# A change to a kernel

A Trainium2 kernel in Tile for eight cores. Each change is traced through the code before it is run; then its result is given, and at the end why.

## The inputs

From the reference program:

~~~python
kernel_name = 'mk_macaron_d1_jaxref_r4_38c966'
~~~

The reference program's inputs, by name, type and shape, before any split over the cores:

~~~text
L0_attn_x: bfloat16 [4, 512, 512]
L0_attn_w_in: bfloat16 [2560, 512]
L0_attn_w_out: bfloat16 [512, 512]
L0_ffn_switch_w: bfloat16 [8, 262144]
L0_ffn_switch_b: bfloat16 [8]
L0_ffn_w1: bfloat16 [8, 32, 32]
L0_ffn_b1: bfloat16 [8, 32]
L0_ffn_w2: bfloat16 [8, 32, 32]
L0_ffn_b2: bfloat16 [8, 32]
L0_ffn_w3: bfloat16 [512, 512]
L0_ffn_b3: bfloat16 [512]
~~~

## The kernel

This version passes the check below.

~~~python
import ml_dtypes
import numpy as np
import concourse.bass as bass
from concourse import mybir
from concourse.libnrt import (
    TRN2_NUM_CORES_PER_NODE as NODE,
    PhysicalAddress,
    get_dma_mask_from_physical,
    logical_to_physical_core_id,
)
BF = mybir.dt.bfloat16
F32 = mybir.dt.float32
U32 = mybir.dt.uint32
I32 = mybir.dt.int32
OP = mybir.AluOpType
AF = mybir.ActivationFunctionType
AX = mybir.AxisListType
GROUPS = [list(range(8))]
LN_EPS = 1e-5
RMS_EPS = 1.1920928955078125e-07
def input_shard_spec():
    return {}
def _constants():
    p = np.arange(128)
    ident = np.eye(128)
    same = (p[:, None] % 32 == p[None, :] % 32)
    spread = np.stack([same & (p[:, None] // 32 == c) for c in range(4)], 1).astype(np.float32)
    diag = (p[:, None] % 32 == np.arange(32)[None, :]).astype(np.float32)
    heads = np.zeros((128, 4, 16))
    for j in range(4):
        heads[p, j, 4 * j + p // 32] = 1.0
    cb = np.concatenate(
        [ident, 2 * ident, diag, heads.reshape(128, 64), spread.reshape(128, 512)], 1
    ).astype(ml_dtypes.bfloat16)
    headsT = heads.transpose(2, 1, 0).reshape(16, 512).astype(ml_dtypes.bfloat16)
    batch = (p[:, None] // 32 == np.arange(4)[None, :]).astype(np.float32)
    odd = np.broadcast_to(np.array([[0.0, 1.0]]), (128, 2))
    cf = np.concatenate([ident, batch, odd], 1).astype(np.float32)
    return cb, headsT, cf
def kernel(tc, ins, outs):
    ET = mybir.EngineType
    with tc.manual_schedule(engines={ET.PE, ET.DVE, ET.Activation, ET.SP, ET.Pool}):
        _body(tc, ins, outs)
def _body(tc, ins, outs):
    ET = mybir.EngineType
    nc = tc.nc
    x = ins["L0_attn_x"]
    w_in, w_out = ins["L0_attn_w_in"], ins["L0_attn_w_out"]
    sw, sb = ins["L0_ffn_switch_w"], ins["L0_ffn_switch_b"]
    w1, b1 = ins["L0_ffn_w1"], ins["L0_ffn_b1"]
    w2, b2 = ins["L0_ffn_w2"], ins["L0_ffn_b2"]
    w3, b3 = ins["L0_ffn_w3"], ins["L0_ffn_b3"]
    out = outs[0]
    cb_np, headsT_np, cf_np = _constants()
    cb_d = nc.inline_tensor(cb_np, name="c_bf")
    headsT_d = nc.inline_tensor(headsT_np, name="c_headsT")
    cf_d = nc.inline_tensor(cf_np, name="c_f32")
    with tc.sbuf_pool(name="c", bufs=1) as cp, tc.sbuf_pool(name="w", bufs=2) as wp, tc.psum_pool(
        name="ps", bufs=4
    ) as pp, tc.psum_pool(name="acc", bufs=3) as ap_, tc.psum_pool(name="dm", bufs=1) as dp:
        def ps(dt=F32, shape=(128, 512)):
            return pp.tile(list(shape), dt, name="ps", tag="ps")
        def acc():
            return ap_.tile([128, 512], F32, name="acc", tag="acc")
        zb = cp.tile([128, 512], BF, name="zb")
        nc.vector.memset(zb[:], 0.0)
        dum = dp.tile([128, 512], F32, name="dum")
        def keep_warm(n):
            for _ in range(n):
                nc.tensor.matmul(dum[:], zb[:, 0:128], zb[:], start=True, stop=True)
        mhalf = cp.tile([128, 8], F32, name="mhalf")
        nc.gpsimd.memset(mhalf[:], -0.5)
        econst = cp.tile([128, 8], F32, name="econst")
        nc.gpsimd.memset(econst[:], float(np.e))
        warm = cp.tile([128, 1], F32, name="warm")
        nc.gpsimd.tensor_tensor(warm[:], econst[:, 0:1], mhalf[:, 0:1], OP.pow)
        sw3 = sw[:, :].rearrange("e (s d) -> s e d", d=512)
        xs = [cp.tile([128, 2, 256], BF, name="xs%d" % g) for g in range(2)]
        ws = cp.tile([128, 8, 256], BF, name="ws")
        cf = cp.tile([128, 134], F32, name="cf")
        xr = cp.tile([128, 2, 512], BF, name="xr")
        W = cp.tile([128, 2, 8, 512], BF, name="W")
        def after(i, what):
            tc.add_manual_dep(
                i.ins, what.ins.name, mybir.DependencyInfo(mybir.DependencyClass.Sync, mybir.DependencyReason.DATA),
                reason="loads start behind an exchange")
        x_rows = x[:, :, :].rearrange("b s d -> (b s) d")
        for arm in tc.SwitchCoreId([ET.SP, ET.Activation], n=NODE):
            r = arm.logical % 8
            for g, eng in enumerate((nc.sync, nc.scalar)):
                eng.dma_start(
                    out=xs[g][:],
                    in_=x[2 * g : 2 * g + 2, r * 64 : r * 64 + 64, :].rearrange("b s (h d) -> (s h) b d", h=2))
            nc.sync.dma_start(out=cf[:], in_=cf_d[:, :])
            for h, eng in enumerate((nc.sync, nc.scalar)):
                eng.dma_start(
                    out=ws[:, 4 * h : 4 * h + 4],
                    in_=sw3[r * 64 : r * 64 + 64, 4 * h : 4 * h + 4, :].rearrange("s e (h d) -> (s h) e d", h=2))
            nc.sync.dma_start(out=xr[:], in_=x_rows[r * 256 : r * 256 + 256, :].rearrange("(t p) d -> p t d", p=128))
        nc.scalar.preload_act_table(AF.Sqrt)
        half_sp = nc.sync.partition_id() % 2
        pid = nc.vector.partition_id()
        slot = (pid // 2) * 2
        half = pid % 2
        wn = cp.tile([128, 2, 2, 32], BF, name="wn")
        nc.gpsimd.dma_start(out=wn[:, 0], in_=w1[:, :, :].rearrange("(c e) f d -> (e f) c d", c=2))
        nc.gpsimd.dma_start(out=wn[:, 1], in_=w2[:, :, :].rearrange("(c e) f d -> (e f) c d", c=2))
        rows = cp.tile([1, 2568], BF, name="rows")
        for w, b in enumerate((b1, b2)):
            nc.gpsimd.dma_start(
                out=rows[:, w * 1024 : w * 1024 + 1024].rearrange("o (e h f) -> o e h f", e=8, h=4),
                in_=b[None, :, None, :].broadcast_to([1, 8, 4, 32]))
        C = cp.tile([128, 864], BF, name="C")
        nc.gpsimd.dma_start(out=C[:], in_=cb_d[:, :])
        nc.gpsimd.dma_start(out=rows[:, 2048:2560], in_=b3[None, :])
        nc.gpsimd.dma_start(out=rows[:, 2560:2568], in_=sb[None, :])
        headsT = cp.tile([16, 4, 128], BF, name="headsT")
        nc.gpsimd.dma_start(out=headsT[:].rearrange("p a b -> p (a b)"), in_=headsT_d[:, :])
        b3row, sbrow = rows[:, 2048:2560], rows[:, 2560:2568]
        ident, ident2, DG = C[:, 0:128], C[:, 128:256], C[:, 256:288]
        HEADS = C[:, 288:352].rearrange("p (j h) -> p j h", j=4)
        SPREAD = C[:, 352:864].rearrange("p (e m) -> p e m", e=4)
        identf = cf[:, 0:128]
        W1all = cp.tile([128, 8, 4, 32], BF, name="W1all")
        nc.vector.memset(W1all[:], 0.0)
        W2all = cp.tile([128, 8, 32], BF, name="W2all")
        ball = cp.tile([128, 2, 8], F32, name="ball")
        epst = cp.tile([128, 1], F32, name="epst")
        nc.vector.memset(epst[:], LN_EPS)
        ones1 = cp.tile([1, 128], BF, name="ones1")
        nc.vector.memset(ones1[:], 1.0)
        onesf = cp.tile([128, 128], F32, name="onesf")
        nc.vector.memset(onesf[:], 1.0)
        near = [(i, i + 1) for i in range(1, 8)]
        every = [[cp.tile([128, hi - lo, 512], BF, name="every%d_%d" % (t, lo)) for lo, hi in near] for t in range(2)]
        def diag_logits(pst, nm):
            msk = wp.tile([128, 8, 32], F32, name="msk" + nm)
            nc.vector.tensor_tensor(
                msk[:], pst.rearrange("p (e m) -> p e m", e=8), DG[:, None, :].broadcast_to([128, 8, 32]), OP.mult)
            part = wp.tile([128, 8], F32, name="part" + nm)
            nc.vector.reduce_sum(part[:], msk[:], AX.X)
            return part
        class Exchange:
            def __init__(self, dst):
                self.dst = dst
                self.cm = tc.collective(replica_groups=GROUPS, shared_outs=[dst], sems=1)
                self.cc = self.cm.__enter__()
            def send(self, src):
                (recv,) = self.cc.sems
                inc = self.cc.remote_dma_broadcast_einops(self.dst, src, remote_sem=recv, repeat="R p f -> S p R f")
                self.cc.wait_inc(recv, inc, acquire=[self.dst])
                self.cm.__exit__(None, None, None)
        def transpose_token_tile(src, dst, t, ev):
            pt = ps(BF, (128, 4, 128))
            for j in range(4):
                nc.tensor.transpose(pt[:, j, :], src[:, j * 128 : (j + 1) * 128], ident)
            ev(dst[:, t], pt[:])
        def layernorms(srcs, dst, keep, scale, st, nm, fill, then):
            mv = wp.tile([128, 2, 2], F32, name="mv" + nm)
            rs = wp.tile([128, 2], F32, name="rs" + nm)
            nb = wp.tile([128, 1], F32, name="nb" + nm)
            def tail(t):
                nc.vector.bn_aggr(mv[:, t, :], st[:, t, :])
                nc.gpsimd.tensor_tensor(rs[:, t : t + 1], mv[:, t, 1:2], mhalf[:, 0:1], OP.pow)
            nc.vector.bn_stats(st[:, 0, 0:6], srcs[0])
            nc.scalar.activation(keep[:, 0], srcs[0], AF.Copy, scale=scale)
            tail(0)
            nc.vector.bn_stats(st[:, 1, 0:6], srcs[1])
            nc.vector.scalar_tensor_tensor(nb[:], mv[:, 0, 0:1], -1.0, rs[:, 0:1], OP.mult, OP.mult)
            nc.scalar.activation(dst[:, 0], srcs[0], AF.Identity, bias=nb[:], scale=rs[:, 0:1])
            tail(1)
            fill()
            then(0)
            nc.vector.tensor_scalar(dst[:, 1], srcs[1], mv[:, 1, 0:1], rs[:, 1:2], OP.subtract, OP.mult)
            then(1)
            nc.scalar.activation(keep[:, 1], srcs[1], AF.Copy, scale=scale)
        RW = cp.tile([128, 2, 64], BF, name="RW")
        exs = [cp.tile([128, 8], F32, name="ex%d" % i) for i in range(2)]
        never = "max_index over 8 values"
        def ffn(L, xT, fin_acc, nm, ex, early):
            top = wp.tile([128, 8], F32, name="top" + nm)
            idx = wp.tile([128, 8], U32, name="idx" + nm)
            nc.vector.max(top[:], L[:])
            nc.vector.max_index(idx[:], top[:], L[:])
            dl = wp.tile([128, 7], F32, name="dl" + nm)
            nc.vector.tensor_scalar(dl[:], top[:, 1:8], top[:, 0:1], None, OP.subtract)
            nc.gpsimd.tensor_tensor(ex[:, 1:8], econst[:, 1:8], dl[:], OP.pow)
            early()
            def expert(k, engines):
                return nc.values_load(
                    idx[0:1, k : k + 1], engines=engines, min_val=0, max_val=7, skip_runtime_bounds_check_because=never)
            H = wp.tile([128, 2, 2, 512], BF, name="H" + nm)
            z = wp.tile([128, 2, 512], BF, name="z" + nm)
            W2 = wp.tile([128, 2, 32], BF, name="W2" + nm)
            ei, ev = [], [expert(k, [ET.DVE]) for k in range(2)]
            for t in range(2):
                for k in range(2):
                    hp = ps()
                    if t == 0:
                        ei.append(expert(k, [ET.PE, ET.Activation]))
                    nc.tensor.matmul(
                        hp[:], W1all[:, bass.ds(ei[k], 1)].rearrange("p o h f -> p (o h f)"),
                        xT[:, t].rearrange("p j m -> p (j m)"), start=True, stop=True)
                    nc.scalar.activation(H[:, t, k], hp[:], AF.Gelu, bias=ball[:, 0, bass.ds(ei[k], 1)])
            w2 = [W2all[:, bass.ds(e, 1), :].rearrange("p o d -> p (o d)") for e in ev]
            nc.vector.tensor_copy(W2[:, 0], w2[0])
            nc.vector.tensor_scalar(W2[:, 1], w2[1], ex[:, 1:2], None, OP.mult)
            sm = wp.tile([128, 1], F32, name="sm" + nm)
            nc.vector.reduce_sum(sm[:], ex[:], AX.X)
            b2s = wp.tile([128, 1], F32, name="b2s" + nm)
            nc.vector.scalar_tensor_tensor(
                b2s[:], ball[:, 1, bass.ds(ev[1], 1)], ex[:, 1:2], ball[:, 1, bass.ds(ev[0], 1)], OP.mult, OP.add)
            rsm = wp.tile([128, 1], F32, name="rsm" + nm)
            nc.vector.reciprocal(rsm[:], sm[:])
            b2g = wp.tile([128, 1], F32, name="b2g" + nm)
            nc.vector.tensor_tensor(b2g[:], b2s[:], rsm[:], OP.mult)
            xb = wp.tile([128, 2, 512], BF, name="xb" + nm)
            for t in range(2):
                nc.vector.tensor_scalar(xb[:, t], xT[:, t].rearrange("p j m -> p (j m)"), b2g[:], None, OP.add)
            for t in range(2):
                o = ps()
                for k in range(2):
                    for h in range(4):
                        g = slice(32 * h, 32 * h + 32)
                        nc.tensor.matmul(
                            o[g, :], W2[g, k], H[g, t, k], start=(k == 0), stop=(k == 1), tile_position=(32 * h, 32 * h))
                for q in range(2):
                    m = slice(256 * q, 256 * q + 256)
                    nc.vector.scalar_tensor_tensor(
                        z[:, t, m], o[:, m], rsm[:], xb[:, t, m], OP.mult, OP.add)
            for t in range(2):
                for j in range(4):
                    nc.tensor.matmul(fin_acc[t][:], z[:, t, j * 128 : (j + 1) * 128], w3T[:, j, :], start=False, stop=(j == 3))
        ev1 = cp.tile([128, 8, 8], F32, name="ev1")
        ex1 = Exchange(ev1[:])
        keep_warm(15)
        st2 = cp.tile([128, 4, 2, 6], F32, name="st2")
        for b in range(4):
            nc.vector.bn_stats(st2[:, b, 0, :], xs[b // 2][:, b % 2, :])
        nc.vector.stream_shuffle(st2[:, :, 1, :], st2[:, :, 0, :], [p ^ 1 for p in range(32)])
        mvs = cp.tile([128, 4, 2], F32, name="mvs")
        for b in range(4):
            nc.vector.bn_aggr(mvs[:, b, :], st2[:, b].rearrange("p h s -> p (h s)"))
        sds = cp.tile([128, 4], F32, name="sds")
        nc.scalar.activation(sds[:], mvs[:, :, 1], AF.Sqrt, bias=epst[:])
        BSEL = cp.tile([128, 128], F32, name="BSEL")
        nc.vector.tensor_scalar(BSEL[:], onesf[:], cf[:, bass.ds(128 + pid // 2, 1)], None, OP.mult)
        nc.vector.transpose(out=RW[:, 0, 0:32], in_=wn[:, 0, 0, :])
        rss = cp.tile([128, 4], F32, name="rss")
        nc.vector.reciprocal(rss[:], sds[:])
        nbs = cp.tile([128, 1], F32, name="nbs")
        nbs_i = nc.vector.scalar_tensor_tensor(nbs[:], mvs[:, 3, 0:1], -1.0, rss[:, 3:4], OP.mult, OP.mult)
        after(nc.sync.dma_start(out=W[:, 0, 0:4], in_=sw3[bass.ds(half_sp * 256, 128), 0:4, :]), nbs_i)
        xsn = cp.tile([128, 4, 256], BF, name="xsn")
        nc.scalar.activation(xsn[:, 3, :], xs[1][:, 1, :], AF.Identity, bias=nbs[:], scale=rss[:, 3:4])
        for b in range(3):
            nc.vector.tensor_scalar(xsn[:, b, :], xs[b // 2][:, b % 2, :], mvs[:, b, 0:1], rss[:, b : b + 1], OP.subtract, OP.mult)
        nc.vector.transpose(out=RW[:, 0, 32:64], in_=wn[:, 1, 0, :])
        nc.vector.transpose(out=RW[:, 1, 0:32], in_=wn[:, 0, 1, :])
        nc.vector.transpose(out=RW[:, 1, 32:64], in_=wn[:, 1, 1, :])
        lps = ps()
        for dc in range(8):
            for b in range(4):
                nc.tensor.matmul(
                    lps[32 * b : 32 * b + 32, 0:256], xsn[:, b, dc * 32 : dc * 32 + 32], ws[:, :, dc * 32 : dc * 32 + 32],
                    start=(dc == 0), stop=(dc == 7), tile_position=(0, 32 * b))
        wps = ps(F32, (128, 8, 64))
        for e in range(8):
            nc.tensor.matmul(wps[:, e], SPREAD[:, e % 4], RW[:, e // 4, :], start=True, stop=True)
        for h in range(4):
            nc.scalar.copy(W1all[32 * h : 32 * h + 32, :, h, :], wps[32 * h : 32 * h + 32, :, 0:32])
        nc.scalar.copy(W2all[:], wps[:, :, 32:64])
        a1 = [acc(), acc()]
        for t in range(2):
            nc.tensor.matmul(a1[t][:], ident2, xr[:, t], start=True, stop=False)
            nc.tensor.matmul(a1[t][:], ones1[:], b3row, start=False, stop=False)
        bps = ps()
        for e in range(16):
            nc.tensor.matmul(bps[:, e : e + 1], rows[:, e * 128 : e * 128 + 128], ones1[:, 0:1], start=True, stop=True)
        keep_warm(2)
        sto = cp.tile([128, 2, 6], F32, name="sto")
        mvo = cp.tile([128, 2, 2], F32, name="mvo")
        nc.vector.bn_stats(sto[:, 0, :], xr[:, 0, :])
        part1 = diag_logits(lps[:, 0:256], "1")
        ex1.send(part1[:])
        sbpad = cp.tile([1, 8, 8], BF, name="sbpad")
        nc.gpsimd.memset(sbpad[:], 0.0)
        for r in range(0, 8, 2):
            nc.gpsimd.tensor_copy(sbpad[:, r, :], sbrow)
        dz = cp.tile([128, 4, 256], F32, name="dz")
        nc.gpsimd.memset(dz[:], 0.0)
        Tt = cp.tile([128, 4, 4], F32, name="Tt")
        nc.gpsimd.memset(Tt[:], 1e-6)
        tt = cp.tile([128, 4, 3], F32, name="tt")
        two = cp.tile([128, 1], F32, name="two")
        nc.gpsimd.memset(two[:], 2.0)
        for e in exs:
            nc.gpsimd.memset(e[:, 0:1], 1.0)
        lst = [cp.tile([128, 2, 12], F32, name="lst%d" % i) for i in range(2)]
        for i, e in enumerate((4 * LN_EPS, LN_EPS)):
            nc.gpsimd.memset(lst[i][:], 0.0)
            nc.gpsimd.memset(lst[i][:, :, 8:9], 512 * e)
        nc.vector.bn_stats(sto[:, 1, :], xr[:, 1, :])
        for t in range(2):
            nc.vector.bn_aggr(mvo[:, t, :], sto[:, t, :])
        nc.vector.tensor_copy(ball[:], bps[:, 0:16].rearrange("p (w e) -> p w e", w=2))
        sdo = cp.tile([128, 2], F32, name="sdo")
        nc.scalar.activation(sdo[:], mvo[:, :, 1], AF.Sqrt, bias=epst[:])
        rso = cp.tile([128, 2], F32, name="rso")
        nc.vector.reciprocal(rso[:], sdo[:])
        xn = cp.tile([128, 2, 512], BF, name="xn")
        xT = cp.tile([128, 2, 4, 128], BF, name="xTa")
        nc.scalar.preload_act_table_set("gelu_and_others")
        def normalise(t):
            nc.vector.tensor_scalar(xn[:, t], xr[:, t], mvo[:, t, 0:1], rso[:, t : t + 1], OP.subtract, OP.mult)
        normalise(0)
        normalise(1)
        l1 = ps()
        nc.tensor.matmul(l1[:, 64:72], ones1[:], sbrow, start=True, stop=True)
        nc.tensor.matmul(l1[:, 0:64], BSEL[:], ev1[:].rearrange("p r e -> p (r e)"), start=True, stop=True)
        xT_ev = []
        for t in range(2):
            transpose_token_tile(xn[:, t], xT, t, lambda o, i: xT_ev.append((o, i)))
        nc.scalar.copy(*xT_ev[0])
        keep_warm(2)
        L1 = wp.tile([128, 8], F32, name="L1")
        e1_done = nc.vector.reduce_sum(L1[:], l1[:, 0:72].rearrange("p (r e) -> p e r", e=8), AX.X)
        w3T = cp.tile([128, 4, 512], BF, name="w3T")
        after(nc.sync.dma_start_transpose(out=w3T[:], in_=w3[:, :]), e1_done)
        winT = cp.tile([128, 5, 4, 512], BF, name="winT")
        for n in (3, 1, 2, 0, 4):
            after(nc.sync.dma_start_transpose(out=winT[:, n], in_=w_in[n * 512 : (n + 1) * 512, :]), e1_done)
        woT = cp.tile([128, 4, 512], BF, name="woT")
        after(nc.sync.dma_start_transpose(out=woT[:], in_=w_out[:, :]), e1_done)
        nc.sync.dma_start(out=W[:, 0, 4:8], in_=sw3[bass.ds(half_sp * 256, 128), 4:8, :])
        nc.sync.dma_start(out=W[:, 1], in_=sw3[bass.ds(half_sp * 256 + 128, 128), :, :])
        x1T_ev = []
        ffn(L1, xT, a1, "1", exs[0], lambda: nc.vector.tensor_copy(*xT_ev[1]))
        nc.scalar.preload_act_table_set("sigmoid_and_others")
        xn2 = cp.tile([128, 2, 512], BF, name="xn2")
        x2T = cp.tile([128, 2, 4, 128], BF, name="x2T")
        x1 = cp.tile([128, 2, 512], F32, name="x1")
        a2 = [acc(), None]
        def inject2():
            keep_warm(3)
            nc.tensor.matmul(a2[0][:], identf, x1[:, 0], start=True, stop=False)
        layernorms(
            [a1[0][:], a1[1][:]], xn2, x1, 0.5, lst[0], "b", inject2,
            lambda t: transpose_token_tile(xn2[:, t], x2T, t, nc.vector.tensor_copy if t else nc.scalar.copy))
        def pair(n, h):
            b = ps(F32, (128, 2, 256))
            for jj in range(2):
                j = 2 * h + jj
                for d in range(4):
                    nc.tensor.matmul(
                        b[:, jj], winT[:, n, d, j * 128 : (j + 1) * 128], x2T[:, :, d, :], start=(d == 0), stop=(d == 3))
            return b
        def big(dt, nm):
            return cp.tile([128, 4, 256], dt, name=nm)
        aa = big(F32, "aa")
        kk, vv, kv = big(BF, "kk"), big(BF, "vv"), big(BF, "kv")
        qq, sq, gt, ng = big(BF, "qq"), big(BF, "sq"), big(BF, "gt"), big(BF, "ng")
        Pc, Pf, uu, hh = big(BF, "Pc"), big(BF, "Pf"), big(BF, "uu"), big(BF, "hh")
        gq, vg, yy = big(BF, "gq"), big(BF, "vg"), big(BF, "yy")
        S = [slice(0, 2), slice(2, 4)]
        fl = "p j m -> p (j m)"
        ch = "p j (c s) -> p (j c) s"
        evc = cp.tile([128, 8, 4], F32, name="evc")
        ms = cp.tile([128, 32], F32, name="ms")
        yb = cp.tile([128, 32], F32, name="yb")
        ybu = cp.tile([128, 32], I32, name="ybu")
        t2 = cp.tile([128, 32], F32, name="t2")
        rib = cp.tile([128, 2, 16], BF, name="rib")
        ssp = ps()
        def rsqrt_pieces():
            yield nc.vector.tensor_scalar(ms[:], ssp[:, 0:32], 1.0 / 32, RMS_EPS, OP.mult, OP.add)
            yield nc.vector.tensor_scalar(ybu[:], ms[:].bitcast(I32), 1, None, OP.logical_shift_right)
            yield nc.vector.tensor_scalar(yb[:].bitcast(I32), ybu[:], -1.0, float(0x5F3759DF), OP.mult, OP.add)
            for it in range(2):
                yield nc.vector.tensor_tensor(t2[:], yb[:], yb[:], OP.mult)
                yield nc.vector.scalar_tensor_tensor(t2[:], t2[:], -0.5, ms[:], OP.mult, OP.mult)
                dst = yb[:] if it < 1 else rib[:].rearrange("p t h -> p (t h)")
                yield nc.vector.scalar_tensor_tensor(dst, t2[:], 1.5, yb[:], OP.add, OP.mult)
        rsq = rsqrt_pieces()
        def p_a(h):
            pa = pair(3, h)
            nc.scalar.activation(aa[:, S[h]], pa[:], AF.Sigmoid, bias=two[:])
        def prefix(h):
            nc.vector.tensor_scalar(aa[:, S[h]], aa[:, S[h]], 0.6, 0.9995, OP.max, OP.min)
            nc.vector.tensor_scalar(
                dz[:, S[h]].rearrange(ch, c=4)[:, :, 0], aa[:, S[h]].rearrange(ch, c=4)[:, :, 0], 1e6, None, OP.mult)
            nc.vector.tensor_tensor_scan(
                Pc[:, S[h]].rearrange(fl), aa[:, S[h]].rearrange(fl), dz[:, S[h]].rearrange(fl), 0.0, OP.mult, OP.max)
        def full_prefix(h):
            tot = Pc[:, S[h]].rearrange("p j (c s) -> p j c s", c=4)[:, :, 0:3, 63]
            nc.gpsimd.tensor_scalar(tt[:, S[h]], tot, 1e-6, None, OP.mult)
            for c in range(3):
                nc.gpsimd.tensor_tensor(Tt[:, S[h], c + 1], Tt[:, S[h], c], tt[:, S[h], c], OP.mult)
            nc.gpsimd.tensor_tensor(
                Pf[:, S[h]].rearrange("p j (c s) -> p j c s", c=4), Pc[:, S[h]].rearrange("p j (c s) -> p j c s", c=4),
                Tt[:, S[h], :, None].broadcast_to([128, 2, 4, 64]), OP.mult)
        def head_sums():
            for t in range(2):
                for j in range(4):
                    nc.tensor.matmul(
                        ssp[:, t * 16 : t * 16 + 16], sq[:, j, t * 128 : (t + 1) * 128], HEADS[:, j, :],
                        start=(j == 0), stop=(j == 3))
        def p_kv(h):
            pk = pair(1, h)
            nc.scalar.activation(kk[:, S[h]], pk[:], AF.Tanh)
            pv = pair(2, h)
            nc.scalar.copy(vv[:, S[h]], pv[:])
        def p_q(h):
            pq = pair(0, h)
            nc.scalar.activation(sq[:, S[h]], pq[:], AF.Square)
            nc.scalar.copy(qq[:, S[h]], pq[:])
        def kv_product(h):
            nc.vector.tensor_tensor(kv[:, S[h]], kk[:, S[h]], vv[:, S[h]], OP.mult)
        def update(j):
            nc.vector.scalar_tensor_tensor(uu[:, j], Pc[:, j], 1.0, kv[:, j], OP.min, OP.mult)
        def scan(j):
            nc.vector.tensor_tensor_scan(hh[:, j], aa[:, j], uu[:, j], 0.0, OP.mult, OP.add)
        p_a(0)
        p_a(1)
        prefix(0)
        p_kv(0)
        prefix(1)
        kv_product(0)
        p_q(0)
        full_prefix(0)
        full_prefix(1)
        nc.gpsimd.tensor_copy(evc[:, 0, 0:1], winT[:, 4, 0, 0:1])
        nc.gpsimd.tensor_copy(evc[:, 0, 0:1], woT[:, 0, 0:1])
        ex2 = Exchange(evc[:])
        for j in range(2):
            update(j)
            scan(j)
        p_q(1)
        pk = pair(1, 1)
        nc.scalar.activation(kk[:, S[1]], pk[:], AF.Tanh)
        head_sums()
        pv = pair(2, 1)
        nc.scalar.copy(vv[:, S[1]], pv[:])
        for _ in range(7):
            next(rsq)
        kv_product(1)
        next(rsq)
        update(2)
        next(rsq)
        scan(2)
        update(3)
        scan(3)
        hl = cp.tile([128, 4], F32, name="hl")
        nc.vector.tensor_copy(hl[:], hh[:, :, 255])
        def p_g(h):
            pg = pair(4, h)
            nc.scalar.activation(gt[:, S[h]], pg[:], AF.Sigmoid)
            nc.scalar.activation(ng[:, S[h]], pg[:], AF.Sigmoid, scale=-1.0)
        p_g(0)
        nc.gpsimd.tensor_tensor(qq[:, S[0]], qq[:, S[0]], gt[:, S[0]], OP.mult)
        p_g(1)
        ex2.send(hl[:])
        rT = ps(BF, (128, 2, 128))
        for t in range(2):
            nc.tensor.transpose(rT[0:16, t, :], rib[:, t, :], ident)
        a2[1] = acc()
        nc.tensor.matmul(a2[1][:], identf, x1[:, 1], start=True, stop=False)
        riT = cp.tile([16, 256], BF, name="riT")
        nc.scalar.copy(riT[:], rT[0:16].rearrange("p t m -> p (t m)"))
        rpb = cp.tile([128, 2, 4, 128], BF, name="rpb")
        for t in range(2):
            rp = ps(F32, (128, 4, 128))
            for j in range(4):
                nc.tensor.matmul(rp[:, j], headsT[:, j, :], riT[:, 128 * t : 128 * t + 128], start=True, stop=True)
            nc.scalar.copy(rpb[:, t], rp[:])
        nc.scalar.preload_act_table_set("gelu_and_others")
        def wo(src, t, js, stop=False):
            for j in js:
                nc.tensor.matmul(
                    a2[t][:], src[:, j, t * 128 : (t + 1) * 128], woT[:, j, :], start=False, stop=(stop and j == 3))
        def v_gate(h):
            nc.vector.tensor_tensor(vg[:, S[h]], vv[:, S[h]], ng[:, S[h]], OP.mult)
            for t in range(2):
                wo(vg, t, (2 * h, 2 * h + 1))
        T = [slice(0, 128), slice(128, 256)]
        car = cp.tile([128, 4], F32, name="car")
        def q_gate(t):
            nc.vector.tensor_tensor(gq[:, :, T[t]], qq[:, :, T[t]], rpb[:, t], OP.mult)
        def carry_in():
            nc.vector.tensor_scalar(
                car[:], evc[:, bass.ds(slot, 1), :].rearrange("p o f -> p (o f)"), cf[:, bass.ds(132 + half, 1)], None, OP.mult)
            nc.gpsimd.tensor_tensor(Pf[:, :, T[1]], Pf[:, :, T[1]], car[:, :, None].broadcast_to([128, 4, 128]), OP.mult)
            for j in range(4):
                nc.vector.scalar_tensor_tensor(
                    hh[:, j, T[0]], Pf[:, j, T[0]], car[:, j : j + 1], hh[:, j, T[0]], OP.mult, OP.add)
        v_gate(0)
        nc.vector.tensor_tensor(qq[:, S[1]], qq[:, S[1]], gt[:, S[1]], OP.mult)
        v_gate(1)
        carry_in()
        keep_warm(2)
        q_gate(0)
        for t in range(2):
            if t:
                nc.vector.tensor_tensor(hh[:, :, T[t]], hh[:, :, T[t]], Pf[:, :, T[t]], OP.add)
                q_gate(1)
            nc.vector.tensor_tensor(yy[:, :, T[t]], hh[:, :, T[t]], gq[:, :, T[t]], OP.mult)
            wo(yy, t, range(4), True)
        xn3 = cp.tile([128, 2, 512], BF, name="xn3")
        x2 = cp.tile([128, 2, 512], F32, name="x2")
        lp2 = ps()
        def logits2(t):
            for dc in range(16):
                q = dc % 4
                nc.tensor.matmul(
                    lp2[32 * q : 32 * q + 32, 0:256], xn3[:, t, dc * 32 : dc * 32 + 32], W[:, t, :, dc * 32 : dc * 32 + 32],
                    start=(t == 0 and dc < 4), stop=(t == 1 and dc >= 12), tile_position=(0, 32 * q))
        ev2 = cp.tile([128, 8, 8], F32, name="ev2")
        ex3 = Exchange(ev2[:])
        a3 = [acc(), None]
        def inject3():
            keep_warm(1)
            nc.tensor.matmul(a3[0][:], ones1[:], b3row, start=True, stop=False)
            nc.tensor.matmul(a3[0][:], identf, x2[:, 0], start=False, stop=False)
        layernorms([a2[0][:], a2[1][:]], xn3, x2, 2.0, lst[1], "c", inject3, logits2)
        part2 = diag_logits(lp2[:, 0:256], "2")
        ex3.send(part2[:])
        l2 = ps()
        nc.tensor.matmul(l2[:, 0:64], ones1[:], sbpad[:].rearrange("p r e -> p (r e)"), start=True, stop=False)
        x3T = cp.tile([128, 2, 4, 128], BF, name="x3T")
        for t in range(2):
            transpose_token_tile(xn3[:, t], x3T, t, nc.scalar.copy)
        a3[1] = acc()
        nc.tensor.matmul(a3[1][:], identf, x2[:, 1], start=True, stop=False)
        nc.tensor.matmul(l2[:, 0:64], onesf[:], ev2[:].rearrange("p r e -> p (r e)"), start=False, stop=True)
        nc.tensor.matmul(a3[1][:], ones1[:], b3row, start=False, stop=False)
        keep_warm(1)
        L2 = wp.tile([128, 8], F32, name="L2")
        nc.vector.reduce_sum(
            L2[:], l2[:, 0:64].rearrange("p (r e) -> p r e", e=8)[:, bass.ds(slot, 2), :].rearrange("p r e -> p e r"), AX.X)
        ffn(L2, x3T, a3, "2", exs[1], lambda: None)
        fin = cp.tile([128, 2, 512], BF, name="fin")
        nc.scalar.activation(fin[:, 0], a3[0][:], AF.Copy, scale=0.5)
        nc.vector.tensor_scalar(fin[:, 1], a3[1][:], 0.5, None, OP.mult)
        o_rows = out[:, :, :].rearrange("b s d -> (b s) d").rearrange("(r t p) d -> t p r d", t=2, p=128)
        with tc.collective(replica_groups=GROUPS, shared_outs=[e[:] for es in every for e in es], sems=14) as cc:
            for arm in tc.SwitchCoreId([ET.Pool, ET.SP, ET.Activation], n=NODE):
                rank = arm.logical % 8
                to = logical_to_physical_core_id(arm.logical - rank, arm.node_id_4, trn_type="TRN2")
                pa = PhysicalAddress.from_phys(to)
                if rank:
                    mask = get_dma_mask_from_physical(arm.pa.phys, to)
                    g = [lo <= rank < hi for lo, hi in near].index(True)
                    for t in range(2):
                        cc.remote_dma(
                            every[t][g][:, rank - near[g][0], :], fin[:, t], remote_sem=cc.sems[7 * t + g], pid=pa.pnc,
                            routing_id=pa.rid, dma_engine_mask=mask)
                else:
                    cc.wait_entry_barrier(synchronizes=[])
                    for t in range(2):
                        for g, (lo, hi) in enumerate(near):
                            n = sum(
                                bin(get_dma_mask_from_physical(
                                    logical_to_physical_core_id(arm.logical + r, arm.node_id_4, trn_type="TRN2"), to)).count("1")
                                for r in range(lo, hi))
                            cc.wait_inc(cc.sems[7 * t + g], n, acquire=[every[t][g][:]])
                    for t in range(2):
                        nc.sync.dma_start(out=o_rows[t, :, 0, :], in_=fin[:, t])
                    for t in range(2):
                        for r in range(1, 8):
                            (nc.sync if r % 2 else nc.scalar).dma_start(out=o_rows[t, :, r, :], in_=every[t][r - 1][:, 0])
~~~

## The check

Each version is built for the chip and then run in the instruction-level simulator with its race detector on. The run must end, and the outputs must be finite and agree with the reference within bounds. A version can fail by a data race, a semaphore race, a deadlock, NaN or inf, wrong values, a read of memory that it has not written, or a refusal by the build. The simulator fills memory that was never written with NaN and refuses most reads of bytes that still belong to an earlier tile. Tile gives a tile its slot at its first write; tiles of one tag take their slots in the order in which the code first writes them, while other ready work may be reordered; a deadlock over slots is found when the kernel is built.

## Change 1, to the kernel above

~~~diff
--- before.py
+++ after.py
@@ -420,6 +420,10 @@
             nc.vector.scalar_tensor_tensor(uu[:, j], Pc[:, j], 1.0, kv[:, j], OP.min, OP.mult)
         def scan(j):
             nc.vector.tensor_tensor_scan(hh[:, j], aa[:, j], uu[:, j], 0.0, OP.mult, OP.add)
+        def p_g(h):
+            pg = pair(4, h)
+            nc.scalar.activation(gt[:, S[h]], pg[:], AF.Sigmoid)
+            nc.scalar.activation(ng[:, S[h]], pg[:], AF.Sigmoid, scale=-1.0)
         p_a(0)
         p_a(1)
         prefix(0)
@@ -435,49 +439,30 @@
         for j in range(2):
             update(j)
             scan(j)
+        p_kv(1)
+        kv_product(1)
         p_q(1)
-        pk = pair(1, 1)
-        nc.scalar.activation(kk[:, S[1]], pk[:], AF.Tanh)
+        p_g(0)
         head_sums()
-        pv = pair(2, 1)
-        nc.scalar.copy(vv[:, S[1]], pv[:])
-        for _ in range(7):
+        p_g(1)
+        update(2)
+        scan(2)
+        for _ in range(2):
             next(rsq)
-        kv_product(1)
-        next(rsq)
-        update(2)
-        next(rsq)
-        scan(2)
         update(3)
+        next(rsq)
         scan(3)
+        next(rsq)
         hl = cp.tile([128, 4], F32, name="hl")
         nc.vector.tensor_copy(hl[:], hh[:, :, 255])
-        def p_g(h):
-            pg = pair(4, h)
-            nc.scalar.activation(gt[:, S[h]], pg[:], AF.Sigmoid)
-            nc.scalar.activation(ng[:, S[h]], pg[:], AF.Sigmoid, scale=-1.0)
-        p_g(0)
         nc.gpsimd.tensor_tensor(qq[:, S[0]], qq[:, S[0]], gt[:, S[0]], OP.mult)
-        p_g(1)
         ex2.send(hl[:])
-        rT = ps(BF, (128, 2, 128))
-        for t in range(2):
-            nc.tensor.transpose(rT[0:16, t, :], rib[:, t, :], ident)
-        a2[1] = acc()
-        nc.tensor.matmul(a2[1][:], identf, x1[:, 1], start=True, stop=False)
-        riT = cp.tile([16, 256], BF, name="riT")
-        nc.scalar.copy(riT[:], rT[0:16].rearrange("p t m -> p (t m)"))
-        rpb = cp.tile([128, 2, 4, 128], BF, name="rpb")
-        for t in range(2):
-            rp = ps(F32, (128, 4, 128))
-            for j in range(4):
-                nc.tensor.matmul(rp[:, j], headsT[:, j, :], riT[:, 128 * t : 128 * t + 128], start=True, stop=True)
-            nc.scalar.copy(rpb[:, t], rp[:])
-        nc.scalar.preload_act_table_set("gelu_and_others")
         def wo(src, t, js, stop=False):
             for j in js:
                 nc.tensor.matmul(
                     a2[t][:], src[:, j, t * 128 : (t + 1) * 128], woT[:, j, :], start=False, stop=(stop and j == 3))
+        a2[1] = acc()
+        nc.tensor.matmul(a2[1][:], identf, x1[:, 1], start=True, stop=False)
         def v_gate(h):
             nc.vector.tensor_tensor(vg[:, S[h]], vv[:, S[h]], ng[:, S[h]], OP.mult)
             for t in range(2):
@@ -493,9 +478,26 @@
             for j in range(4):
                 nc.vector.scalar_tensor_tensor(
                     hh[:, j, T[0]], Pf[:, j, T[0]], car[:, j : j + 1], hh[:, j, T[0]], OP.mult, OP.add)
+        next(rsq)
         v_gate(0)
+        next(rsq)
         nc.vector.tensor_tensor(qq[:, S[1]], qq[:, S[1]], gt[:, S[1]], OP.mult)
+        next(rsq)
+        next(rsq)
+        next(rsq)
         v_gate(1)
+        rT = ps(BF, (128, 2, 128))
+        for t in range(2):
+            nc.tensor.transpose(rT[0:16, t, :], rib[:, t, :], ident)
+        riT = cp.tile([16, 256], BF, name="riT")
+        nc.scalar.copy(riT[:], rT[0:16].rearrange("p t m -> p (t m)"))
+        rpb = cp.tile([128, 2, 4, 128], BF, name="rpb")
+        for t in range(2):
+            rp = ps(F32, (128, 4, 128))
+            for j in range(4):
+                nc.tensor.matmul(rp[:, j], headsT[:, j, :], riT[:, 128 * t : 128 * t + 128], start=True, stop=True)
+            nc.scalar.copy(rpb[:, t], rp[:])
+        nc.scalar.preload_act_table_set("gelu_and_others")
         carry_in()
         keep_warm(2)
         q_gate(0)
~~~

### Trace

**1. Hunks.**
- Hunk 1 defines `p_g` earlier. It touches `pair(4, h)` (tag `ps`), `gt` and `ng`.
- Hunk 2 issues `p_kv(1)`, `kv_product(1)`, `p_q(1)`, `p_g(0)`, `head_sums()`, `p_g(1)`, then `update`/`scan` of 2 and 3 mixed with four `next(rsq)`. It drops the open-coded `pk`/`pv` and moves the `rT`, `riT`, `rpb` and gelu-table lines away. `a2[1] = acc()` goes after `def wo`.
- Hunk 3 puts five `next(rsq)` around `v_gate(0)` and the `qq` product, then the `rT`/`riT`/`rpb` block after `v_gate(1)`.

**2. Generator count.** Are there exactly as many steps as yields? `rsqrt_pieces` yields 3, then 2 × 3, so 9. The calls are 2 (the loop), 1 after `update(3)`, 1 after `scan(3)`, 1 before `v_gate(0)`, 1 after it, and 3 after the `qq` product: 9. No StopIteration occurs, and the ninth writes `rib` (`dst ... else rib`). The `rT` transposes that read `rib` come later in the code, so they read written bytes.

**3. Pieces and `ssp`.** Piece 1 reads `ssp[:, 0:32]`. `head_sums()` writes columns 0–15 for t=0 and 16–31 for t=1, and precedes the first `next`. It reads all four `j` of `sq`: j=0,1 from `p_q(0)` and j=2,3 from `p_q(1)`, which now stands before it. The scratch tiles `ms`, `yb`, `ybu` and `t2` are touched by no interleaved instruction: `update` uses `uu`, `Pc`, `kv`; `scan` uses `hh`, `aa`, `uu`; `v_gate` uses `vg`, `vv`, `ng`.

**4. Names.** `p_g` uses `gt`, `ng`, `S` and `pair`, all bound above. `p_kv(1)` writes `kk[:, S[1]]` and `vv[:, S[1]]`, exactly what the removed lines wrote. `kv_product(1)` follows and precedes `update(2)`. `update(2)` reads `Pc[:, 2]` from `prefix(1)`. `hl` reads `hh[:, :, 255]` after `scan(3)`, so all four columns exist. `T`, used by `carry_in` and `q_gate`, is still bound before them.

**5. Slots of tag `ps` (4).** First writes run: p_a0, p_a1, pk0, pv0, pq0, pk1, pv1, pq1, pg0, ssp, pg1, rT, rp0, rp1, lp2. Does any tile need a slot whose last reader sits behind it? With four slots, pk1 takes p_a1's (Sigmoid on ScalarE), pq1 takes pv0's (copy), pg0 takes pq0's, ssp takes pk1's (Tanh), pg1 takes pv1's, and rT, rp0, rp1 and lp2 take, in some order, those of pq1 (Square and copy), pg0 (two Sigmoids), ssp (rsq piece 1) and pg1. Each releasing reader precedes the new tile's first write in the code. Its own inputs come from still earlier instructions, so no ring forms.

**6. Cross-engine order.** ScalarE: Tanh, copy, Square, copy, four Sigmoids, then the `riT` copy. That copy waits on TensorE's `rT`, which waits on VectorE piece 9. VectorE before piece 9 needs `ng[:, S[0]]`, `gt[:, S[1]]` and `qq[:, S[1]]`, all issued on ScalarE before `riT`. TensorE before `rT` holds the `wo(vg, ...)` matmuls, which need `v_gate(0)` and `v_gate(1)`. `v_gate(1)` follows piece 9 on VectorE and needs nothing from `rT`. The chain ends.

**7. Accumulators.** Could a `wo` matmul with `start=False` reach `a2[1]` before its start? `nc.tensor.matmul(a2[1][:], identf, x1[:, 1], start=True, ...)` still precedes `v_gate(0)`. Tag `acc` has 3 slots: a1[0], a1[1], a2[0]; `a2[1]` takes a1[0]'s, whose readers are in `layernorms` "b". `x1[:, 1]` is the last activation there. The Trainium skill's PSUM page says a `first_mm` clears bits of its whole bank; `a2[0]`, `a2[1]`, `ssp` and `rT` are separate live tiles in separate banks, so nobody's partial sum is cleared. `head_sums` groups run one after the other, t=0 finished before t=1 starts.

**8. Exchange.** `hl` and `ex2.send` need no arrival in `evc`, so each core sends before its `carry_in`. The `evc` touches reading `winT[:, 4]` and `woT` still precede `Exchange(evc[:])`, and no transposing DMA is added, so the Trainium skill's debugging-hangs warning about transposes beside remote writes gains no new case. `evc` is read only in `carry_in`, after the send's `acquire=[self.dst]`. Which engine carries that wait is not printed; nothing before the send depends on anything after it.

**9. Tables and `qq`.** The gelu preload now follows the `rpb` copies, still after all Sigmoid, Tanh and Square work and before `ffn` "2". The GpSimd product on `qq[:, S[0]]` still follows `p_g(0)` and `p_q(0)`; `head_sums` reads `sq`, not `qq`. `q_gate(0)` reads `rpb` after both copies and `qq` after both products. Every operand keeps its earlier engine, memory and dtype.

**10. Weighing.** The change reorders the same arithmetic. The riskiest access is the `rT` transpose of `rib`, closed by the third `next(rsq)` before `v_gate(1)`, which is the ninth piece. No fault was found; the forecast is a pass.

Verdict before the run: it passes the check (chance of passing: 91 in 100).

### Result

The version passed the check.

## Why change 1 passed

A near version read memory that it had not written, or went out of bounds:

~~~text
concourse.bass_interp.WorkerFailure: Worker process crashed during simulation: 1 (exit code 1), 2 (exit code 1), 3 (exit code 1), 4 (exit code 1), 5 (exit code 1), 6 (exit code 1), 7 (exit code 1), 8 (exit code 1)
Worker 1 raised RuntimeError: Attempt to read data for psum tensor ps_1268 (id: 19) accessed memory that's potentially conflicting with
- ps_1345 (line 62, id: 25)
(The other workers' errors are in this exception's `raised`, and on stderr.)
~~~

From that version to this one:

~~~diff
--- before.py
+++ after.py
@@ -421,4 +421,8 @@
         def scan(j):
             nc.vector.tensor_tensor_scan(hh[:, j], aa[:, j], uu[:, j], 0.0, OP.mult, OP.add)
+        def p_g(h):
+            pg = pair(4, h)
+            nc.scalar.activation(gt[:, S[h]], pg[:], AF.Sigmoid)
+            nc.scalar.activation(ng[:, S[h]], pg[:], AF.Sigmoid, scale=-1.0)
         p_a(0)
         p_a(1)
@@ -439,19 +443,18 @@
         kv_product(1)
         p_q(1)
+        p_g(0)
+        head_sums()
+        p_g(1)
         update(2)
         scan(2)
+        for _ in range(2):
+            next(rsq)
         update(3)
         next(rsq)
         scan(3)
+        next(rsq)
         hl = cp.tile([128, 4], F32, name="hl")
         nc.vector.tensor_copy(hl[:], hh[:, :, 255])
-        def p_g(h):
-            pg = pair(4, h)
-            nc.scalar.activation(gt[:, S[h]], pg[:], AF.Sigmoid)
-            nc.scalar.activation(ng[:, S[h]], pg[:], AF.Sigmoid, scale=-1.0)
-        p_g(0)
-        head_sums()
         nc.gpsimd.tensor_tensor(qq[:, S[0]], qq[:, S[0]], gt[:, S[0]], OP.mult)
-        p_g(1)
         ex2.send(hl[:])
         def wo(src, t, js, stop=False):
@@ -476,14 +479,12 @@
                 nc.vector.scalar_tensor_tensor(
                     hh[:, j, T[0]], Pf[:, j, T[0]], car[:, j : j + 1], hh[:, j, T[0]], OP.mult, OP.add)
-        for _ in range(2):
-            next(rsq)
+        next(rsq)
         v_gate(0)
         next(rsq)
         nc.vector.tensor_tensor(qq[:, S[1]], qq[:, S[1]], gt[:, S[1]], OP.mult)
-        for _ in range(3):
-            next(rsq)
+        next(rsq)
+        next(rsq)
+        next(rsq)
         v_gate(1)
-        for _ in range(2):
-            next(rsq)
         rT = ps(BF, (128, 2, 128))
         for t in range(2):
~~~

The easiest place to break was the first piece of `rsq`, which reads `ssp[:, 0:32]`; `ssp` is written only by `head_sums()`. In this version `head_sums()` stands after `p_g(0)`, ahead of `update(2)`, so all nine `next(rsq)` calls follow it. The writes themselves follow both `p_q` calls, which fill `sq`.

The near version shows what that placement prevents. There the first `next(rsq)` came right after `update(3)`, while `head_sums()` came later, after `p_g(0)`. Piece 1 therefore stood in the code ahead of the only write of its operand. By the check's stated rule a tile gets its slot at its first write, so `ssp` had no slot of its own filled yet. The message reports a read of psum tensor `ps_1268` that is "potentially conflicting with" `ps_1345`. The message does not give their names in the code, but its ids match a count: taking the PSUM tiles in the order in which the code asks for them, with `dum` as 1, `ssp` is the 19th and the `pk` of `p_kv(1)` the 25th. With four slots, `ssp` takes its slot from that same `pk`, so the early read fell on bytes of the older tile.

The second dependence is `rib`: the ninth `next(rsq)` writes it before the `rT` transposes read it. The slot of `ssp` also turns over safely, since piece 1, the only reader of `ssp`, stands ahead of the first writes of `rT`, `rp0`, `rp1` and `lp2`. The pass is a simulator result; a chip was not run.

The trace in hindsight. The forecast was right. Step 3 decided it: "`head_sums()` ... precedes the first `next`" is exactly what the near version violated. Step 2 recounts to nine calls for nine yields, and step 5's order of first writes recounts, with `rT`, `rp0`, `rp1` and `lp2` behind the reader of `ssp`. The closing step ranked `rT` reading `rib` as the riskiest access, while the near version broke at `ssp`, which step 3 had closed. Step 8 left open which engine carries the exchange wait: `wait_inc` as called here, with `acquire=[self.dst]` alone, holds no engine, and later accesses of `evc`, here in `carry_in`, wait for the count. The pass shows that the build found no slot deadlock, as step 5 forecast.

To carry over. When the pieces of a generator are spread among other work, check that the producer of the first piece's operand, here `head_sums()` for `ssp`, stands ahead of the first `next`, and that the last piece stands ahead of the reader of its result.
